# A change to a kernel

A Trainium2 kernel in Tile for eight cores. Each change is traced through the code before it is run; then its result is given, and at the end why.

## The inputs

From the reference program:

~~~python
kernel_name = 'mk_seq_postln_d1_jaxref_r8_549e9b'
_drawn_inputs = setup_float32
def setup_float32(seed: int=0):
    np.random.seed(seed)
    _w = jnp.asarray
    def _L0_attn_setup():
        import jax, jax.numpy as jnp
        import numpy as np
        HEAD_NUM = 16
        NEG_BIG = 1000000.0
        key = jax.random.key(0)
        ks = jax.random.split(key, 5)
        E = 128
        B, S = (1, 512)
        x = jax.random.normal(ks[0], (B, S, E), dtype=jnp.float32)
        W1 = jax.random.normal(ks[1], (E, 3 * E), dtype=jnp.float32) * (1.0 / np.sqrt(E))
        b1 = jax.random.normal(ks[2], (3 * E,), dtype=jnp.float32) * 0.02
        Wp = jax.random.normal(ks[3], (E, E), dtype=jnp.float32) * (1.0 / np.sqrt(E))
        bp = jax.random.normal(ks[4], (E,), dtype=jnp.float32) * 0.02
        return {'x': x, 'W1': W1, 'b1': b1, 'Wp': Wp, 'bp': bp}
    _L0_attn_in = _L0_attn_setup()
    def _L0_ffn_setup():
        import jax, jax.numpy as jnp
        import numpy as np
        DIM = 128
        def _reference_tuple_inner(x, W_r, W_k, W_v, mu_r, mu_k):
            B, T, C = x.shape
            x_prev = jnp.concatenate([jnp.zeros((B, 1, C), x.dtype), x[:, :-1, :]], axis=1)
            xr = mu_r * x + (1.0 - mu_r) * x_prev
            xk = mu_k * x + (1.0 - mu_k) * x_prev
            r = jax.nn.sigmoid(jnp.einsum('btc,dc->btd', xr, W_r))
            k = jnp.einsum('btc,dc->btd', xk, W_k)
            k_act = jnp.square(jax.nn.relu(k))
            out = r * jnp.einsum('btc,dc->btd', k_act, W_v)
            new_state = x[:, -1, :]
            return (out, new_state)
        key = jax.random.key(0)
        ks = jax.random.split(key, 6)
        B, T, C = (8, 256, DIM)
        x = jax.random.normal(ks[0], (B, T, C), dtype=jnp.float32)
        s = 1.0 / np.sqrt(C)
        W_r = jax.random.uniform(ks[1], (C, C), jnp.float32, -s, s)
        W_k = jax.random.uniform(ks[2], (C, C), jnp.float32, -s, s)
        W_v = jax.random.uniform(ks[3], (C, C), jnp.float32, -s, s)
        mu_r = jax.random.uniform(ks[4], (C,), jnp.float32)
        mu_k = jax.random.uniform(ks[5], (C,), jnp.float32)
        return {'x': x, 'W_r': W_r, 'W_k': W_k, 'W_v': W_v, 'mu_r': mu_r, 'mu_k': mu_k}
    _L0_ffn_in = _L0_ffn_setup()
    _d = {'L0_attn_x': _L0_attn_in['x'], 'L0_attn_W1': _L0_attn_in['W1'], 'L0_attn_b1': _L0_attn_in['b1'], 'L0_attn_Wp': _L0_attn_in['Wp'], 'L0_attn_bp': _L0_attn_in['bp'], 'L0_ffn_W_r': _L0_ffn_in['W_r'], 'L0_ffn_W_k': _L0_ffn_in['W_k'], 'L0_ffn_W_v': _L0_ffn_in['W_v'], 'L0_ffn_mu_r': _L0_ffn_in['mu_r'], 'L0_ffn_mu_k': _L0_ffn_in['mu_k']}
    _x0 = _d['L0_attn_x']
    _d['L0_attn_x'] = jax.random.normal(jax.random.fold_in(jax.random.key(0), 1), (16, 512, 128), dtype=_x0.dtype)
    del _x0
    return _d
def setup_float32(seed=0):
    import zlib
    import numpy as np
    out = dict(_drawn_inputs(seed))
    spreads = {}
    factors = {'L0_attn_b1': 3.065, 'L0_attn_bp': 2.784, 'L0_ffn_W_r': 3.182, 'L0_ffn_mu_r': 6.298}
    for name, (base, spread) in spreads.items():
        noise = np.random.default_rng([zlib.crc32(name.encode()), seed]).standard_normal(out[name].shape)
        drawn = base * np.exp(spread * noise) if base else spread * noise
        out[name] = jnp.asarray(drawn.astype(out[name].dtype))
    for name, factor in factors.items():
        out[name] = (out[name] * factor).astype(out[name].dtype)
    return out
def setup_inputs():
    return {k: jnp.asarray(v).astype(jnp.bfloat16) for k, v in setup_float32(0).items()}
~~~

## The kernel

This version passes the check below. Parts that the changes do not touch are left out, as marked.

~~~python
import concourse.bass as bass
from concourse import mybir
BF = mybir.dt.bfloat16
F32 = mybir.dt.float32
ALU = mybir.AluOpType
ACT = mybir.ActivationFunctionType
PSUM = bass.MemoryType.PSUM
def input_shard_spec():
    return {"L0_attn_x": (("core_a", "core_b", "hbm"), None, None)}
def kernel(tc, ins, outs):
    nc = tc.nc
    x, W1, b1 = ins["L0_attn_x"], ins["L0_attn_W1"], ins["L0_attn_b1"]
    Wp, bp = ins["L0_attn_Wp"], ins["L0_attn_bp"]
    W_r, W_k, W_v = ins["L0_ffn_W_r"], ins["L0_ffn_W_k"], ins["L0_ffn_W_v"]
    mu_r, mu_k = ins["L0_ffn_mu_r"], ins["L0_ffn_mu_k"]
    out = outs[0]
    out_v = out[:, :, :].rearrange("(r b) (t p two) f -> b t p r (two f)", b=2, p=64, two=2)
    B, T, NB, H = 2, 512, 4, 16
    E = mybir.EngineType
    ENG = {E.PE, E.Activation, E.DVE, E.Pool}
# ... lines 21 to 26 stand in the diff
        tc.tile_pool(name="work", bufs=3) as wp,
        tc.tile_pool(name="probs", bufs=20) as prp,
        tc.tile_pool(name="ps_s", bufs=2, space=PSUM) as ps_s,
        tc.tile_pool(name="ps_pv", bufs=2, space=PSUM) as ps_pv,
        tc.tile_pool(name="ps_t", bufs=2, space=PSUM) as ps_t,
    ):
        x_tok = cp.tile([128, NB, B, 128], BF, name="x_tok")
        xv = x[:, :, :].rearrange("b (t p) e -> t p b e", p=128)
        w1 = cp.tile([128, H, 3, 8], BF, name="w1")
        bias_b = [cp.tile([128, 1], BF, name=f"bias_b{k}") for k in range(2)]
        nc.sync.dma_start(out=x_tok[:, 0], in_=xv[0])
        nc.scalar.dma_start(out=w1[:].rearrange("p h s d -> p (h s d)"), in_=W1[:, :])
        b1v = b1.rearrange("(h s d) -> s h d", s=3, d=8)
        bias_row = cp.tile([1, H, 8], BF, name="bias_row")
        nc.sync.dma_start(out=bias_row[:], in_=b1v[0].unsqueeze(0))
        for t in range(1, NB):
            nc.sync.dma_start(out=x_tok[:, t], in_=xv[t])
            if t == 1:
                nc.sync.dma_start(out=bias_b[0][:], in_=b1v[0].unsqueeze(2))
        nc.sync.dma_start(out=bias_b[1][:], in_=b1v[2].unsqueeze(2))
# ... lines 47 to 57 left out
        if True:
            with tc.manual_schedule(engines=ENG):
                one = cp.tile([128, 1], BF, name="one")
                nc.vector.memset(one[:], 1.0)
                ones = one[:].broadcast_to([128, 128])
                zero = cp.tile([128, 1], BF, name="zero")
                nc.vector.memset(zero[:], 0.0)
                half = cp.tile([128, 1], BF, name="half")
                nc.vector.memset(half[:], -0.5)
                warm = cp.tile([1, 1], F32, name="warm")
                nc.scalar.activation(warm[:], one[0:1, :], ACT.Exp)
                ident = cp.tile([128, 128], BF, name="ident")
                nc.vector.memset(ident[:], 1.0)
                nc.gpsimd.affine_select(ident[:], ident[:], pattern=[[-1, 128]], compare_op=ALU.is_equal,
                                        fill=0.0, base=0, channel_multiplier=1)
# ... lines 73 to 75 left out
                nc.gpsimd.affine_select(hb[:], hb[:], pattern=[[-8, 16]], compare_op=ALU.is_ge,
                                        fill=0.0, base=0, channel_multiplier=1)
                nc.gpsimd.affine_select(hb[:], hb[:], pattern=[[8, 16]], compare_op=ALU.is_ge,
                                        fill=0.0, base=7, channel_multiplier=-1)
                nc.vector.tensor_reduce(out=hm[:], in_=hb[:].rearrange("p (g i) -> p i g", i=4),
                                        axis=mybir.AxisListType.X, op=ALU.add)
                hm8 = cp.tile([128, 8], F32, name="hm8")
                nc.vector.tensor_reduce(out=hm8[:], in_=hb[:].rearrange("p (g i) -> p i g", i=8),
                                        axis=mybir.AxisListType.X, op=ALU.add)
# ... lines 85 to 90 stand in the diff
                junk = cp.tile([128, 32], BF, name="junk")
                nhalf = cp.tile([128, 2], F32, name="nhalf")
                nc.vector.memset(nhalf[:], -0.5)
# ... lines 94 to 101 stand in the diff
                x1T = cp.tile([128, B, T + 2], BF, name="x1T")
                hx8 = cp.tile([128, 8, 128], BF, name="hx8")
                bpz = cp.tile([128, 128], BF, name="bpz")
                mu_f = cp.tile([128, 2, 2], F32, name="mu_f")
                wmix = cp.tile([128, 2, 2, 128], BF, name="wmix")
                wv_t = cp.tile([128, 128], BF, name="wv_t")
# ... lines 108 to 110 left out
                def task(eng, cost, deps, fn, prio, at=0, acquire=None, uses=(), wait=60):
                    k = len(tasks)
                    tasks.append(dict(eng=eng, cost=cost, deps=[d for d in deps if d is not None], fn=fn, prio=prio,
                                      at=at, acquire=acquire, uses=list(uses), wait=wait))
                    return k
                PE, AC, DV, PO, ALL = "PE", "AC", "DV", "PO", "ALL"
                HOP = {(PE, PE): 0, (PE, AC): 195, (PE, DV): 195, (DV, DV): 127, (DV, PE): 170, (DV, AC): 140,
                       (DV, PO): 155, (PO, DV): 75, (PO, PE): 125, (PO, PO): 75, (AC, PE): 130, (AC, PO): 175,
                       (AC, DV): 140, (AC, AC): 130, (PO, AC): 100, (PE, PO): 195}
                def arrange(bufs):
                    users = {}
                    for k, t in enumerate(tasks):
                        for key in t["uses"]:
                            users.setdefault(key, []).append(k)
                    end, free, rings, order = {}, {PE: 0, AC: 0, DV: 0, PO: 0, "FLAG": 0}, {r: [] for r in bufs}, []
                    engines = [PE, AC, DV, PO]
                    left = set(range(len(tasks)))
                    def start_of(k):
                        t = tasks[k]
                        if any(d not in end for d in t["deps"]):
                            return None
                        on = [] if t["eng"] == ALL else [t["eng"]]
                        s = max([t["at"]] + [free[e] for e in on] +
                                [end[d] + HOP.get((tasks[d]["eng"], t["eng"]), 0) for d in t["deps"]])
                        if t["acquire"]:
                            ring = rings[t["acquire"][0]]
                            if len(ring) >= bufs[t["acquire"][0]]:
                                for u in users[ring[-bufs[t["acquire"][0]]]]:
# ... lines 139 to 142 left out
                    def run(s, k):
                        t = tasks[k]
                        if t["acquire"]:
                            rings[t["acquire"][0]].append(t["acquire"][1])
                        end[k] = free[t["eng"]] = s + t["cost"]
                        order.append(k)
                        left.remove(k)
                    while left:
# ... lines 151 to 153 left out
                        s, k = min(((s, k) for s, k in ready if s <= first + tasks[k]["wait"]), key=lambda v: (tasks[v[1]]["prio"], v[1]))
                        t = tasks[k]
                        if t["eng"] == ALL:
                            end[k] = s
                            for e, cost in t["cost"].items():
                                free[e] = max(free[e], s) + cost
                            order.append(k)
# ... lines 161 to 164 left out
                slots = [(b, qb, kb, gp) for qb in range(NB) for b in range(B)
                         for kb in [qb] + list(range(qb)) for gp in range(2)]
                first_slot = {}
                gate = {k for k, (b, qb, kb, gp) in enumerate(slots) if (b, qb) == (0, 1)}
                for k, (b, qb, kb, gp) in enumerate(slots):
                    first_slot.setdefault((b, qb), k)
                def warm_up(out, n):
                    nc.tensor.matmul(out[:, 0:n], ones, half[:].broadcast_to([128, n]), start=True, stop=True)
                def warm_up0():
                    if "gps" in st:
                        return
                    if "warm" not in st:
                        st["warm"] = ps_pv.tile([128, 512], F32, name="pv", tag="pv")
                    warm_up(st["warm"], 128)
                for k in range(17):
                    task(PE, 107, [], warm_up0, 1000, at=2060 + 108 * k + (1200 if k > 8 else 0),
                         acquire=None if k else ("pv", "warm"), uses=[] if k else ["warm"])
                t_hx8 = task(PO, 1000, [], lambda: nc.gpsimd.tensor_copy(
# ... lines 183 to 200 stand in the diff
                    key = ("prep", t, b0)
                    copy = {AC: nc.scalar.copy, DV: nc.vector.tensor_copy}
                    def tr():
                        ps = st[key, "x"] = ps_t.tile([128, 8, 128], BF, name="ps_x", tag="t")
                        for b in range(n):
                            for i in range(nt):
                                nc.tensor.transpose(ps[:, b * nt + i], x_tok[:, t + i, b0 + b], ident[:])
                    a = task(PE, 107 * m, [], tr, x_pr, at=arrive, acquire=("t", (key, "x")))
                    a = task(x_on, 65 + 66 * m + (60 if x_on == AC else 0), [a] + list(x_after), lambda: copy[x_on](
                        xs, st[key, "x"][:, 0:m].rearrange("p (b t) c -> p b (t c)", b=n)), x_pr, uses=[(key, "x")])
                    w = st.get("wqk")
                    if w is None:
                        w = st["wqk"] = task(DV, 150, [a], wqk_regroup, pr, at=3000)
                    two = m == 4
                    def mm(name, parts):
                        if t:
                            st[key, name] = ps_t.tile([128, 512], F32, name="ps_qk", tag="t")
                        ps = st[key, name]
# ... lines 219 to 221 left out
                    def bias_mm():
                        st[key, "q"] = (ps_pv.tile([128, 512], F32, name="pv", tag="pv") if b0 else
                                        ps_t.tile([128, 512], F32, name="ps_qk", tag="t"))
                        nc.tensor.matmul(st[key, "q"][:, 0:128], bias_row[:].rearrange("p h d -> p (h d)"), one[0:1, :].broadcast_to([1, 128]),
                                         start=True, stop=False)
                    def got(i):
                        name, o = ("q", 0) if i == 0 else ("k", 0) if two else ("q", 256)
                        return st[key, name][:, o:o + m * 128].rearrange("p (b t) -> p b t", b=n)
                    bias = None
                    if t == 0:
                        bias = task(PE, 107, [], bias_mm, pr, at=3020 if b0 == 0 else 3500, acquire=("pv" if b0 else "t", (key, "q")))
                    mq = mk = task(PE, 100 * m + 100 * m * (not two) + 110 * (t == 0), [a, w, bias],
                                   lambda: mm("q", [0] if two else [0, 1]), pr, acquire=("t", (key, "q")) if t else None,
                                   wait=60 if t or b0 else 250)
                    if two:
                        mk = task(PE, 100 * m, [a, w], lambda: mm("k", [1]), pr, acquire=("t", (key, "k")))
                    def evac(i, dst):
                        if t == 0:
                            nc.vector.tensor_scalar(dst, got(i), CLAMP, -CLAMP, op0=ALU.min, op1=ALU.max)
                        elif i == 0:
                            nc.vector.tensor_scalar(dst, got(i), bias_b[0][:], None, op0=ALU.add)
                        else:
                            nc.vector.tensor_copy(dst, got(i))
                    q = task(DV, 90 + 133 * m, [mq] + list(qk_after), lambda: evac(0, qs), pr, uses=[(key, "q")])
                    k = task(DV, 65 + 133 * m, [mk] + list(qk_after), lambda: evac(1, ks), pr, uses=[(key, "k" if two else "q")])
# ... lines 247 to 275 stand in the diff
                            nc.vector.tensor_reduce(out=mx[:, i, :, min(t, 2)], in_=src[:, :, t * 128:(t + nt) * 128],
                                                    axis=A_X, op=ALU.max, apply_absolute_value=True)
                        if then:
                            then()
                    return task(DV, 130 + 534 * nt + (400 if then else 0), [d[b, t] for d in (T_QD, T_K) for b in range(B)],
                                reds, pr)
                def bound(dst, m):
# ... lines 283 to 293 stand in the diff
                    nc.vector.tensor_tensor(R["p"][:], mx[:, 0, :, 1], R["k"][:], ALU.mult)
                c0 = col_max(0, 1, -16)
# ... lines 296 to 304 stand in the diff
                    bound(st["gps"], st["g", 0]["p"])
                e = task(PE, 60, [e], h2, -13.9, acquire=("pv", "g"))
                def h3():
                    nc.vector.tensor_scalar(junk[:], st["gps"][:, 0:32], SAFE / SCALE, None, op0=ALU.is_le, op1=ALU.min,
                                            accum_out=sfl[:, 0:1])
                    nc.vector.tensor_scalar(sfl[:, 1:2], sfl[:, 0:1], SCALE, None, op0=ALU.mult)
                    nc.vector.tensor_scalar(qd[:, 1, 128:256], qd[:, 1, 128:256], sfl[:, 0:1], None, op0=ALU.mult)
                t_safe = task(DV, 520, [e], h3, -13.9, uses=["g"], wait=400)
                spread(1, 1, -12, [t_safe])
                def g0():
                    d = cp.tile([128, 2, B], F32, name="g_d")
                    nc.vector.tensor_scalar(d[:], mx[:, :, :, 0], CLAMP, 1e6, op0=ALU.is_ge, op1=ALU.mult)
                    nc.vector.tensor_tensor(mx[:, :, :, 0], mx[:, :, :, 0], d[:], ALU.add)
                t_d = task(DV, 270, [t_safe], g0, -11.9)
                def g1():
                    R = st["g", 3] = dict(m=cp.tile([128, 2, B], F32, name="g_m"), p=cp.tile([128, B], BF, name="g_p"))
                    nc.vector.tensor_reduce(out=R["m"][:], in_=mx[:], axis=mybir.AxisListType.X, op=ALU.max)
                    nc.vector.tensor_tensor(R["p"][:], R["m"][:, 0], R["m"][:, 1], ALU.mult)
                t_g = col_max(2, 2, -9, g1)
                tasks[t_g]["deps"] += [t_d, T_Q[1, 1]]
                def g2():
                    ps = st["gf"] = ps_t.tile([128, 512], F32, name="ps_g", tag="t")
                    bound(ps, st["g", 3]["p"])
                t_g = task(PE, 60, [t_g], g2, -20, acquire=("t", "gf"))
                t_g = task(DV, 170, [t_g], lambda: nc.vector.tensor_scalar(
                    junk[:], st["gf"][:, 0:32], SAFE / SCALE, None, op0=ALU.is_gt, op1=ALU.max, accum_out=flag[:]), -20, uses=["gf"], wait=400)
# ... lines 331 to 339 stand in the diff
                    nc.tensor.matmul(ps[0:1, 0:128], one[0:1, :], bp_row[:], start=False, stop=True)
                t_bp = task(PE, 400, [t_if], bpmm, 10, acquire=("t", "bp"))
                t_bp = task(DV, 198, [t_bp, t_c2], lambda: nc.vector.tensor_copy(bpz[0:1], st["bp"][0:1, 0:128]), 10,
                            uses=["bp"])
                def mus():
                    nc.vector.tensor_copy(mu_f[:, :, 0], mu_col[:])
                    nc.vector.tensor_scalar(mu_f[:, :, 1], mu_col[:], -1.0, 1.0, op0=ALU.mult, op1=ALU.add)
                t_mu = task(DV, 140, [], mus, 12, at=22000)
                def wtr():
                    ps = st["w"] = ps_t.tile([128, 8, 128], BF, name="ps_w", tag="t")
                    for k in range(3):
                        nc.tensor.transpose(ps[:, k], wf_raw[:, k], ident[:])
                t_w = task(PE, 250, [t_if], wtr, 12, acquire=("t", "w"))
                T_W = []
                for k in range(2):
                    for c in range(2):
                        T_W.append(task(DV, 192, [t_w, t_mu], lambda k=k, c=c: nc.vector.tensor_scalar(
                            wmix[:, k, c], st["w"][:, k], mu_f[:, k, c:c + 1], None, op0=ALU.mult), 12, uses=["w"]))
                T_W.append(task(DV, 131, [t_w], lambda: nc.vector.tensor_scalar(
                    wv_t[:], st["w"][:, 2], 0.5, None, op0=ALU.mult), 12, uses=["w"]))
                live_s, live_p, live_pv = {}, {}, {}
# ... lines 361 to 393 stand in the diff
                    start = kb == qb and gp == 0 and b == b0
                    if start:
                        st["bank"] = ps_pv.tile([128, 512], F32, name="pv", tag="pv")
                        st["pv", b0, qb] = live_pv[b0, qb] = st["bank"][:, 0:288].rearrange("p (b h d) -> p b h d", b=B, d=9)
                    live_p.pop(k)
# ... lines 399 to 407 stand in the diff
                    if st.get("bank") is not None:
                        nc.tensor.matmul(st["bank"][:, 320:448], zero[:].broadcast_to([128, 128]),
                                         zero[:].broadcast_to([128, 128]), start=False, stop=False, skip_group_check=True)
                for k in range(130):
                    task(PE, 66, [], filler, 1000, at=10000 + 290 * k)
                def tail(last_pv, b0, n, qb, pr):
                    bs = slice(b0, b0 + n)
                    key = ("tail", b0, qb)
                    R = {}
                    def new(name, shape, dt, **kw):
                        R[name] = wp.tile(shape, dt, name=name, tag=name, **kw)
                        return R[name]
                    def new_ps(name, shape, dt):
                        R[name] = ps_t.tile(shape, dt, name="ps_" + name, tag="t")
                        return R[name]
                    pv = lambda: st["pv", b0, qb][:, bs]
                    t = task(DV, 65 + 100 * n, [last_pv, t_if], lambda: nc.vector.reciprocal(
                        new("rec", [128, n, H], F32)[:], pv()[:, :, :, 8]), pr, uses=[("pv", b0, qb)])
                    t = task(DV, 69 + 133 * n, [t], lambda: nc.vector.tensor_tensor(
                        new("a", [128, n, H, 8], BF)[:], pv()[:, :, :, 0:8],
                        R["rec"][:].unsqueeze(3).broadcast_to([128, n, H, 8]), ALU.mult), pr, uses=[("pv", b0, qb)])
                    def tr_a():
                        ps = new_ps("aT", [128, 8, 128], BF)
                        for b in range(n):
                            nc.tensor.transpose(ps[:, b], R["a"][:, b].rearrange("p h d -> p (h d)"), ident[:])
                    t = task(PE, 70 * n, [t], tr_a, pr, acquire=("t", (key, 1)))
# ... lines 434 to 436 left out
                    t = task(DV, 65 + 67 * n, [t], ev_a, pr, uses=[(key, 1)])
                    def proj():
                        ps = new_ps("1", [128, 4, 128], F32)
                        for b in range(n):
                            nc.tensor.matmul(ps[:, b], xT[:, b0 + b, qb * 128:(qb + 1) * 128], ident[:], start=True, stop=False)
                            nc.tensor.matmul(ps[:, b], ones, bpz[:], start=False, stop=False)
# ... lines 443 to 486 left out
                    t = task(PE, 300 * n, [t] + before + T_W, ffn1, pr, acquire=("t", (key, 4)))
                    kr = task(DV, 65 + 133 * n, [t], lambda: nc.vector.tensor_scalar(
                        new("kr", [128, n, 128], BF)[:], R["2"][:, 0, 0:n], 0.0, None, op0=ALU.max), pr, uses=[(key, 4)])
                    th = task(AC, 50 + 107 * n, [t, kr], lambda: nc.scalar.activation(
                        new("th", [128, n, 128], BF)[:], R["2"][:, 1, 0:n], ACT.Tanh, scale=0.5), pr - 1, uses=[(key, 4)])
                    ka = task(DV, 69 + 67 * n, [kr], lambda: nc.vector.tensor_tensor(
                        new("ka", [128, n, 128], BF)[:], R["kr"][:], R["kr"][:], ALU.mult), pr)
# ... lines 494 to 497 left out
                    t = task(PE, 70 * n, [ka], ffn2, pr, acquire=("t", (key, 5)))
                    t = task(DV, 69 + 133 * n, [t, th], lambda: nc.vector.scalar_tensor_tensor(
                        new("u", [128, n, 128], F32)[:], R["th"][:], 1.0, R["3"][:, 0:n], op0=ALU.add, op1=ALU.mult), pr,
                        uses=[(key, 5)])
                    t = task(DV, 69 + 133 * n, [t], lambda: nc.vector.tensor_tensor(
                        new("s2", [128, n, 128], F32)[:], R["u"][:], R["x1"][:], ALU.add), pr)
                    t = ln(t, lambda: R["s2"], "n", [])
                    ts = []
                    for b in range(n):
# ... lines 507 to 510 left out
                        ts.append(task(DV, 256, [t], ap2, pr))
                    def send():
                        k = qb + (b0 if n == 1 else 0)
# ... lines 514 to 516 left out
                                                           repeat="R (p two) f -> S p R two f",
                                                           sizes={"two": 2})
                        st["cc"].wait_inc(st["cc"].sems[k], 16 * n, acquire=[ev[:]])
                        for b in range(n):
                            nc.sync.dma_start(out=out_v[b0 + b][qb], in_=ev[:, :, b].rearrange("p r two f -> p r (two f)"))
                    task(PO, 300, ts, send, pr)
# ... lines 523 to 540 stand in the diff
                order = arrange({"s": 2, "t": 2, "p": 20, "pv": 2})
                cut = order.index(t_if)
                for k in order[:cut]:
                    tasks[k]["fn"]()
                def exact_attention():
                    for p in live_p.values():
                        nc.gpsimd.memset(p[:], 1.0)
                    for pv in live_pv.values():
                        nc.vector.memset(pv[:], 1.0)
                    nc.vector.tensor_copy(hbf[:], hb[:])
                    a_s = cp.tile([128, B, NB, 128], BF, name="a_s")
                    qf = cp.tile([128, B, T], BF, name="qf")
                    kf = cp.tile([128, B, T], BF, name="kf")
                    vf = cp.tile([128, B, NB, H, 8], BF, name="vf")
                    for b in range(B):
                        ps = ps_t.tile([128, 512], F32, name="f_q0", tag="t")
                        nc.tensor.matmul(ps[:], wqk[:, 0], xT[:, b], start=True, stop=True)
                        nc.vector.tensor_scalar(qf[:, b], ps[:], bias_b[0][:], SCALE, op0=ALU.add, op1=ALU.mult)
                        ps = ps_t.tile([128, 512], F32, name="f_k0", tag="t")
                        nc.tensor.matmul(ps[:], wqk[:, 1], xT[:, b], start=True, stop=True)
                        nc.vector.tensor_copy(kf[:, b], ps[:])
                        ps = ps_t.tile([128, NB, H, 8], F32, name="f_v0", tag="t")
                        for t in range(NB):
                            nc.tensor.matmul(ps[:, t], xT[:, b, t * 128:t * 128 + 128], w1[:, :, 2, :], start=True, stop=True)
                        nc.vector.tensor_copy(vf[:, b], ps[:])
                    with tc.For_i(0, H) as h:
                        for b in range(B):
                            qh = wp.tile([128, T], BF, name="f_q", tag="f_q")
                            nc.vector.tensor_scalar(qh[:], qf[:, b], hbf[:, bass.ds(h, 1)], None, op0=ALU.mult)
                            for qb in range(NB):
                                w = (qb + 1) * 128
                                ps = ps_t.tile([128, 512], F32, name="f_s", tag="t")
# ... lines 573 to 575 left out
                                nc.gpsimd.affine_select(sm[:, 0:w], sm[:, 0:w], pattern=[[-1, w]], compare_op=ALU.is_ge,
                                                        fill=-1e6, base=128 * qb, channel_multiplier=1)
# ... lines 578 to 581 left out
                                nc.scalar.activation(e[:, 0:w], sm[:, 0:w], ACT.Exp, bias=nm[:], accum_out=l[:])
                                ps = ps_t.tile([128, 8, 128], BF, name="f_t", tag="t")
                                for kb in range(qb + 1):
                                    nc.tensor.transpose(ps[:, kb], e[:, kb * 128:(kb + 1) * 128], ident[:])
                                eT = wp.tile([128, NB, 128], BF, name="f_eT", tag="f_eT")
                                nc.vector.tensor_copy(eT[:, 0:qb + 1], ps[:, 0:qb + 1])
                                ps = ps_t.tile([128, 512], F32, name="f_o", tag="t")
                                for kb in range(qb + 1):
                                    nc.tensor.matmul(ps[:, 0:8], eT[:, kb], vf[:, b, kb, bass.ds(h, 1), :],
                                                     start=kb == 0, stop=kb == qb)
                                nc.vector.reciprocal(l[:], l[:])
                                nc.vector.tensor_scalar(a_s[:, b, qb, bass.ds(h * 8, 8)], ps[:, 0:8], l[:], None, op0=ALU.mult)
                    for b in range(B):
                        for qb in range(NB):
                            ps = ps_t.tile([128, 8, 128], BF, name="f_at", tag="t")
                            nc.tensor.transpose(ps[:, 0], a_s[:, b, qb], ident[:])
                            aT = wp.tile([128, 128], BF, name="f_aT", tag="f_aT")
                            nc.vector.tensor_scalar(aT[:], ps[:, 0], bias_b[1][:], None, op0=ALU.add)
                            ps = ps_t.tile([128, 512], F32, name="f_p", tag="t")
                            nc.tensor.matmul(ps[:, 0:128], wp_sb[:], aT[:], start=True, stop=True)
                            xs = xT[:, b, qb * 128:qb * 128 + 128]
# ... lines 603 to 608 stand in the diff
                    exact_attention()
                with tc.collective(replica_groups=[list(range(8))], sems=5, shared_outs=[e[:] for e in every]) as cc:
                    st["cc"] = cc
                    for k in order[cut + 1:]:
                        tasks[k]["fn"]()
~~~

## The check

Each version is built for the chip and then run in the instruction-level simulator with its race detector on. The run must end, and the outputs must be finite and agree with the reference within bounds. A version can fail by a data race, a semaphore race, a deadlock, NaN or inf, wrong values, a read of memory that it has not written, or a refusal by the build. The simulator fills memory that was never written with NaN and refuses most reads of bytes that still belong to an earlier tile. Tile gives a tile its slot at its first write; tiles of one tag take their slots in the order in which the code first writes them, while other ready work may be reordered; a deadlock over slots is found when the kernel is built.

## Change 1, to the kernel above

~~~diff
--- before.py
+++ after.py
@@ -21,6 +21,7 @@
     SAFE = 60.0
     CLAMP = 6.25
     SCALE = float(8.0 ** -0.5)
+    NEG = -1e6
     EPS = 1e-5
     with (
         tc.tile_pool(name="const", bufs=1) as cp,
@@ -85,6 +86,19 @@
                 hm4 = cp.tile([128, 4, 128], BF, name="hm4")
                 nc.gpsimd.tensor_copy(hm4[:], hm[:].unsqueeze(2).broadcast_to([128, 4, 128]))
                 hbf = cp.tile([128, 16], F32, name="hbf")
+                pm = cp.tile([128, 8, 2], F32, name="pm")
+                nc.vector.memset(pm[:], 0.0)
+                nc.vector.memset(pm[0:64, :, 0], 1.0)
+                nc.vector.memset(pm[64:128, :, 1], 1.0)
+                neg = cp.tile([128, 64], BF, name="neg")
+                neg0 = cp.tile([128, 192], BF, name="neg0")
+                nc.vector.memset(neg[:], 0.0)
+                nc.vector.memset(neg0[:], -64.0)
+                for m_ in (neg0[:].rearrange("p (e q) -> p e q", q=64)[:, 0:3:2], neg[:].unsqueeze(1)):
+                    for hf in range(2):
+                        ms = m_[64 * hf:64 * hf + 64]
+                        nc.gpsimd.affine_select(ms, ms, pattern=[[0, ms.shape[1]], [1, 64]], compare_op=ALU.is_ge, fill=NEG, base=0,
+                                                channel_multiplier=-1)
                 mx = cp.tile([128, 2, B, 3], F32, name="mx")
                 sfl = cp.tile([128, 2], F32, name="sfl")
                 flag = cp.tile([128, 1], F32, name="flag")
@@ -94,8 +108,9 @@
                 xT = cp.tile([128, B, T], BF, name="xT")
                 qd = cp.tile([128, B, T], BF, name="qd")
                 kT = cp.tile([128, B, T], BF, name="kT")
-                q4 = cp.tile([128, B, 4, 128], BF, name="q4")
                 q8 = cp.tile([128, B, NB, 8, 128], BF, name="q8")
+                kd = cp.tile([128, B, NB, 2, 4, 64], BF, name="kd")
+                vd = cp.tile([128, B, NB, 2, H, 9], BF, name="vd")
                 qz = cp.tile([128, B, H, 128], BF, name="qz")
                 hx = cp.tile([128, 16, 128], BF, name="hx")
                 vt = cp.tile([128, B, NB, H, 9], BF, name="vt")
@@ -183,18 +198,20 @@
                     hx8[:], hm8[:].unsqueeze(2).broadcast_to([128, 8, 128])), -50, at=2800)
                 def consts2():
                     nc.gpsimd.memset(vt[:, :, :, :, 8:9], 1.0)
+                    nc.gpsimd.tensor_copy(vd[:, :, :, :, :, 8].rearrange("p b t a h -> p (b t a) h"),
+                                          pm[:].rearrange("p i e -> p (i e)").unsqueeze(1).broadcast_to([128, 16, 16]))
                     nc.gpsimd.memset(x1T[:, :, 0:2], 0.0)
                     nc.gpsimd.memset(bpz[:], 0.0)
-                t_c2 = task(PO, 750, [t_hx8], consts2, -50)
+                t_c2 = task(PO, 1100, [t_hx8], consts2, -50)
                 t_hx = task(PO, 1830, [t_c2], lambda: nc.gpsimd.tensor_copy(
                     hx[:], hb[:].unsqueeze(2).broadcast_to([128, 16, 128])), -50)
                 def wqk_regroup():
                     nc.vector.tensor_copy(wqk[:].rearrange("p s (h d) -> p s h d", d=8),
                                           w1[:, :, 0:2, :].rearrange("p h s d -> p s h d"))
-                T_K, T_Q, T_V, T_QD = {}, {}, {}, {}
+                T_K, T_Q, T_V, T_QD, T_KD, T_VD = {}, {}, {}, {}, {}, {}
                 V_MM = []
                 A_X = mybir.AxisListType.X
-                def prep(t, nt, b0, n, arrive, x_on, x_pr, pr, v_pr, x_after=(), qk_after=()):
+                def prep(t, nt, b0, n, arrive, x_on, x_pr, pr, x_after=(), qk_after=()):
                     lo, hi, m = t * 128, (t + nt) * 128, n * nt
                     bs = slice(b0, b0 + n)
                     xs, qs, ks = xT[:, bs, lo:hi], qd[:, bs, lo:hi], kT[:, bs, lo:hi]
@@ -247,29 +264,47 @@
                     for b in range(b0, b0 + n):
                         for i in range(t, t + nt):
                             T_K[b, i], T_QD[b, i] = k, q
+                    V_MM.append((key, t, nt, b0, n, a))
+                def prep_v(key, t, nt, b0, n, a, pr_t, pr_d, v_after):
+                    bs = slice(b0, b0 + n)
                     def vmm():
-                        ps = st[key, "v"] = ps_t.tile([128, B, 2, H, 8], F32, name="ps_v", tag="t")
-                        for b in range(n):
-                            for i in range(nt):
-                                nc.tensor.matmul(ps[:, b, i], xT[:, b0 + b, lo + i * 128:lo + i * 128 + 128],
-                                                 w1[:, :, 2, :], start=True, stop=True)
-                    V_MM.append((key, t, nt, b0, n, vmm, a, v_pr))
-                def prep_v(key, t, nt, b0, n, vmm, a, v_pr, v_after):
-                    m = n * nt
-                    bs = slice(b0, b0 + n)
-                    v = task(PE, 100 * m, [a] + list(v_after), vmm, v_pr, acquire=("t", (key, "v")))
-                    v = task(DV, 65 + 133 * m, [v, t_c2], lambda: nc.vector.tensor_copy(
-                        vt[:, bs, t:t + nt, :, 0:8], st[key, "v"][:, 0:n, 0:nt]), v_pr, uses=[(key, "v")])
+                        ps = st[key, "v"] = ps_t.tile([128, B, H, 8], F32, name="ps_v", tag="t")
+                        for b in range(n):
+                            nc.tensor.matmul(ps[:, b], xT[:, b0 + b, t * 128:t * 128 + 128], w1[:, :, 2, :], start=True, stop=True)
+                    v = task(PE, 60 * n, [a] + list(v_after), vmm, pr_t, acquire=("t", (key, "v")))
+                    v = task(DV, 65 + 133 * n, [v, t_c2], lambda: nc.vector.tensor_copy(
+                        vt[:, bs, t, :, 0:8], st[key, "v"][:, 0:n]), pr_t, uses=[(key, "v")])
                     for b in range(b0, b0 + n):
-                        for i in range(t, t + nt):
-                            T_V[b, i] = v
+                        T_V[b, t] = v
+                    for tt in range(t, t + nt):
+                        def vmmd(tt=tt):
+                            ps = st[key, "vd", tt] = ps_t.tile([128, B, 2, H, 8], F32, name="ps_v", tag="t")
+                            for b in range(n):
+                                for hf in range(2):
+                                    o = tt * 128 + hf * 64
+                                    for e in range(2):
+                                        nc.tensor.matmul(ps[64 * e:64 * e + 64, b, hf], xT[:, b0 + b, o:o + 64], w1[:, :, 2, :],
+                                                         start=True, stop=True)
+                        def vevd(tt=tt):
+                            for b in range(n):
+                                nc.vector.tensor_tensor(
+                                    vd[:, b0 + b, tt, :, :, 0:8], st[key, "vd", tt][:, b],
+                                    pm[:].rearrange("p i e -> p (i e)").unsqueeze(1).unsqueeze(3).broadcast_to([128, 2, 16, 8]), ALU.mult)
+                        v = task(PE, 220 * n, [a] + list(v_after), vmmd, pr_d + 8 * (tt - t), acquire=("t", (key, "vd", tt)))
+                        v = task(DV, 335 * n, [v, t_c2], vevd, pr_d + 8 * (tt - t), uses=[(key, "vd", tt)])
+                        for b in range(b0, b0 + n):
+                            T_VD[b, tt] = v
                 def spread(t, b, pr, deps=()):
                     blk = slice(t * 128, t * 128 + 128)
                     n, dst, mask_, on, cost = (
-                        (4, q4[:, b], hm4, None, 335), (8, q8[:, b, t], hx8, t_hx8, 602), (16, qz[:, b], hx, t_hx, 1135),
-                        (8, q8[:, b, t], hx8, t_hx8, 602))[t]
+                        (16, qz[:, b], hx, t_hx, 1135) if t == 2 else (8, q8[:, b, t], hx8, t_hx8, 602))
                     T_Q[b, t] = task(DV, cost, [T_QD[b, t], on] + list(deps), lambda: nc.vector.tensor_tensor(
                         dst, qd[:, b, blk].unsqueeze(1).broadcast_to([128, n, 128]), mask_[:], ALU.mult), pr)
+                def spread_k(t, b, pr, deps=()):
+                    eng, e, cost = (PO, nc.gpsimd, 560) if t else (DV, nc.vector, 335)
+                    T_KD[b, t] = task(eng, cost, [T_K[b, t]] + list(deps), lambda: e.tensor_tensor(
+                        kd[:, b, t], kT[:, b, t * 128:t * 128 + 128].rearrange("p (a k) -> p a k", a=2).unsqueeze(2).broadcast_to([128, 2, 4, 64]),
+                        hm4[:, :, 0:64].unsqueeze(1).broadcast_to([128, 2, 4, 64]), ALU.mult), pr)
                 def col_max(t, nt, pr, then=None):
                     def reds():
                         for i, src in enumerate((qd, kT)):
@@ -283,11 +318,13 @@
                     for b in range(B):
                         nc.tensor.matmul(dst[:, 16 * b:16 * b + 16], m[:, b:b + 1].broadcast_to([128, 128]), hb[:],
                                          start=True, stop=True)
-                prep(0, 1, 0, 1, 2500, DV, -20, -20, -5)
-                spread(0, 0, -19.9)
-                prep(0, 1, 1, 1, 2580, DV, -19, -19, -5)
-                spread(0, 1, -18)
-                prep(1, 1, 0, 2, 4000, AC, -17, -17, -3)
+                prep(0, 1, 0, 1, 2500, DV, -20, -20)
+                spread_k(0, 0, -19.9)
+                prep(0, 1, 1, 1, 2580, DV, -19, -19)
+                spread_k(0, 1, -18)
+                prep(1, 1, 0, 2, 4000, AC, -17, -17)
+                spread_k(1, 0, -16)
+                spread_k(1, 1, -15.9)
                 def h1():
                     R = st["g", 0] = dict(k=cp.tile([128, B], F32, name="h_k"), p=cp.tile([128, B], BF, name="h_p"))
                     nc.vector.tensor_tensor(R["k"][:], mx[:, 1, :, 0], mx[:, 1, :, 1], ALU.max)
@@ -296,9 +333,9 @@
                 c1 = col_max(1, 1, -15, h1)
                 tasks[c1]["deps"].append(c0)
                 spread(1, 0, -13.8, [c1])
-                for v in V_MM:
-                    prep_v(*v, [c1])
-                prep(2, 2, 0, 2, 5500, DV, -13, -10, 9, [T_Q[0, 1]], [T_Q[0, 1]])
+                for v in V_MM[:2]:
+                    prep_v(*v, -11.5, -12, [c1])
+                prep(2, 2, 0, 2, 5500, DV, -13, -10, [T_Q[0, 1]], [T_Q[0, 1]])
                 e = c1
                 def h2():
                     st["gps"] = ps_pv.tile([128, 512], F32, name="pv", tag="pv")
@@ -331,9 +368,12 @@
                 for t in (2, 3):
                     for b in range(B):
                         spread(t, b, first_slot[b, t] - 20, [t_g])
-                prep_v(*V_MM[-1], [t_g])
-                t_flag = task("FLAG", 400, [t_g], lambda: None, -20)
+                    for b in range(B):
+                        spread_k(t, b, first_slot[b, t] - 20, [t_g])
+                t_flag = task("FLAG", 400, [t_g] + [d[b, 0] for d in (T_V, T_VD) for b in range(B)], lambda: None, -20)
                 t_if = task(ALL, {PE: 1000, AC: 450, DV: 600, PO: 1200}, [t_flag], None, -20)
+                prep_v(*V_MM[2], 6, -3, [t_if])
+                prep_v(*V_MM[3], 16, 9, [t_if])
                 def bpmm():
                     ps = st["bp"] = ps_t.tile([128, 512], F32, name="ps_bp", tag="t")
                     nc.tensor.matmul(ps[0:1, 0:128], bias_b[1][:], wp_sb[:], start=True, stop=False)
@@ -361,33 +401,50 @@
                 def shift(k):
                     s = st["s", k] = live_s[k] = ps_s.tile([128, 2, 512], F32, name="s", tag="s")
                     for gg in range(2):
-                        nc.tensor.matmul(s[:, gg], ones, half[:].broadcast_to([128, 512]), start=True, stop=False)
+                        nc.tensor.matmul(s[:, gg, 0:384], ident[:], neg0[:].unsqueeze(1).broadcast_to([128, 2, 192]),
+                                         start=True, stop=False, skip_group_check=True)
+                def diag_scores(k):
+                    b, qb, kb, gp = slots[k]
+                    if qb:
+                        for gg in range(2):
+                            o = st["s", k][:, gg, 0:384].rearrange("p (i e q) -> p i e q", i=2, q=64)[:, :, 0:3:2]
+                            nc.tensor.matmul(o, ident[:], neg[:].unsqueeze(1).unsqueeze(1).broadcast_to([128, 2, 2, 64]),
+                                             start=True, stop=False, skip_group_check=True)
+                    for i in range(2):
+                        for hf in range(2):
+                            for gg in range(2):
+                                g, o = 2 * gp + gg, 192 * i + 128 * hf
+                                r = slice(32 * g, 32 * g + 32)
+                                nc.tensor.matmul(st["s", k][:, gg, o:o + 128 - 64 * hf], kd[r, b, qb, hf, 2 * i:2 * i + 2],
+                                                 qd[r, b, qb * 128 + 64 * hf:qb * 128 + 128],
+                                                 start=False, stop=True, skip_group_check=True)
                 def scores(k):
                     b, qb, kb, gp = slots[k]
                     if qb:
                         st["s", k] = live_s[k] = ps_s.tile([128, 2, 512], F32, name="s", tag="s")
+                    if kb == qb:
+                        return diag_scores(k)
                     s = st["s", k]
                     kk = kT[:, b, kb * 128:kb * 128 + 128]
                     if qb == 1 and b == 0:
                         warm_up(s[:, 1], 512)
                     for gg in range(2):
                         g = 2 * gp + gg
-                        if qb == 0:
-                            r = slice(32 * g, 32 * g + 32)
-                            nc.tensor.matmul(s[:, gg], kk[r], q4[r, b], start=False, stop=True)
-                        elif qb == 2:
+                        if qb == 2:
                             nc.tensor.matmul(s[:, gg], kk, qz[:, b, 4 * g:4 * g + 4], start=True, stop=True)
                         else:
                             r = slice(64 * gg, 64 * gg + 64)
                             nc.tensor.matmul(s[:, gg], kk[r], q8[r, b, qb, 4 * gp:4 * gp + 4], start=True, stop=True)
                 def expo(k):
+                    b, qb, kb, gp = slots[k]
                     live_s.pop(k)
-                    p = st["p", k] = live_p[k] = prp.tile([128, 8, 128], BF, name="p", tag="p")
-                    nc.scalar.activation(p[:], st["s", k][:], ACT.Exp, scale=sfl[:, 1:2] if k in gate else SCALE)
-                def mask(k):
-                    p = st["p", k]
-                    nc.gpsimd.affine_select(p[:], p[:], pattern=[[0, 8], [1, 128]], compare_op=ALU.is_ge,
-                                            fill=0.0, base=0, channel_multiplier=-1)
+                    p = live_p[k] = prp.tile([128, 8, 128], BF, name="p", tag="p")
+                    st["p", k] = p[:]
+                    n = 384 if kb == qb else 512
+                    if kb == qb:
+                        st["p", k] = p[:, 0:6].rearrange("p i q -> p (i q)").rearrange("p (i q) -> p i q", q=192)
+                    nc.scalar.activation(p[:].rearrange("p i q -> p (i q)")[:, 0:2 * n].rearrange("p (a q) -> p a q", a=2),
+                                         st["s", k][:, :, 0:n], ACT.Exp, scale=sfl[:, 1:2] if k in gate else SCALE)
                 def pvmm(k):
                     b, qb, kb, gp = slots[k]
                     b0 = b if qb == NB - 1 else 0
@@ -399,9 +456,13 @@
                     pv, p = st["pv", b0, qb], st["p", k]
                     last = gp == 1 and kb == (qb - 1 if qb else 0)
                     for i in range(8):
-                        h = 8 * (i // 4) + 4 * gp + i % 4 if qb in (1, 3) else 8 * gp + i
-                        nc.tensor.matmul(pv[:, b, h], p[:, i], vt[:, b, kb, h], start=start and i == 0,
-                                         stop=last, skip_group_check=True)
+                        if kb == qb:
+                            h, hf = 8 * gp + 2 * (i % 4), i // 4
+                            nc.tensor.matmul(pv[64 * hf:128, b, h:h + 2], p[:, i % 4, 128 * hf:192 - 64 * (not hf)], vd[:, b, qb, hf, h:h + 2],
+                                             start=start and i == 0, stop=last, skip_group_check=True)
+                        else:
+                            h = 8 * (i // 4) + 4 * gp + i % 4 if qb in (1, 3) else 8 * gp + i
+                            nc.tensor.matmul(pv[:, b, h], p[:, i], vt[:, b, kb, h], start=False, stop=last, skip_group_check=True)
                     if last and (b == 1 or qb == NB - 1):
                         st["bank"] = None
                 def filler():
@@ -523,18 +584,20 @@
                 prev_exp = prev_pv = None
                 for k, (b, qb, kb, gp) in enumerate(slots):
                     ring = ("s", ("s", k))
-                    deps = [T_Q[b, qb], T_K[b, kb], T_K[b, qb], t_if if qb > 1 else None]
+                    diag = kb == qb
+                    deps = ([T_QD[b, qb], T_KD[b, qb], t_safe if (b, qb) == (1, 1) else None] if diag else
+                            [T_Q[b, qb], T_K[b, kb]]) + [t_if if qb > 1 else None]
                     if qb == 0:
-                        deps.append(task(PE, 850 if k < 2 else 430, [], lambda k=k: shift(k), -30 if k < 2 else k - 20.5, at=350, acquire=ring))
-                    sc = task(PE, 330 if qb == 0 else 640 if (b, qb) == (0, 1) else 540 if qb == 2 else 385, deps, lambda k=k: scores(k), k - (20 if k < 12 else 6), wait=80,
+                        deps.append(task(PE, 650 if k < 2 else 325, [], lambda k=k: shift(k),
+                                         -30 if k < 2 else k - 20.5, at=350, acquire=ring))
+                    cost = (300 if qb == 0 else 400) if diag else 640 if (b, qb) == (0, 1) else 540 if qb == 2 else 385
+                    sc = task(PE, cost, deps, lambda k=k: scores(k), k - (20 if k < 12 else 6), wait=80,
                               acquire=ring if qb else None)
-                    prev_exp = task(AC, 997 if k in gate else 904, [sc, t_safe if k in gate else None], lambda k=k: expo(k), k - 4, uses=[("s", k)], acquire=("p", ("p", k)))
+                    prev_exp = task(AC, (997 if k in gate else 904) - 213 * diag, [sc, t_safe if k in gate else None], lambda k=k: expo(k), k - 4, uses=[("s", k)], acquire=("p", ("p", k)))
                     e = prev_exp
-                    if kb == qb:
-                        e = task(PO, 1033, [e], lambda k=k: mask(k), k - 3)
                     b0 = b if qb == NB - 1 else 0
                     start = kb == qb and gp == 0 and b == b0
-                    prev_pv = task(PE, 200, [e, prev_pv, T_V[b, kb]], lambda k=k: pvmm(k), k, uses=[("p", k)],
+                    prev_pv = task(PE, 200, [e, prev_pv, T_VD[b, qb] if diag else T_V[b, kb]], lambda k=k: pvmm(k), k, uses=[("p", k)],
                                    acquire=("pv", ("pv", b0, qb)) if start else None)
                     if gp == 1 and kb == (qb - 1 if qb else 0) and (b == 1 or qb == NB - 1):
                         tail(prev_pv, b0, 1 if qb == NB - 1 else 2, qb, k - 12)
@@ -603,6 +666,7 @@
                             nc.vector.tensor_tensor(xs, ps[:, 0:128], xs, ALU.add)
                     nc.gpsimd.memset(wp_sb[:], 0.0)
                     nc.gpsimd.memset(kT[:], 0.0)
+                    nc.gpsimd.memset(kd[:], 0.0)
                 unsafe = nc.values_load(flag[0:1, 0:1].bitcast(mybir.dt.int32), engines=[E.PE, E.Activation, E.DVE, E.Pool, E.SP], min_val=0, max_val=0x3F800000,
                                         skip_runtime_bounds_check_because="the flag is the result of a comparison, 0.0 or 1.0")
                 with tc.If(unsafe > 0, preferred_fallthrough_block=False):
~~~

### Trace

1. The diff, hunk by hunk.
   - `NEG = -1e6`.
   - Constants: `pm` [128,8,2] F32, `neg` [128,64], `neg0` [128,192]; two halves of `affine_select` on each of the last two.
   - `q4` removed; `kd` [128,2,4,2,4,64] and `vd` [128,2,4,2,16,9] added.
   - `consts2` writes column 8 of `vd`. `T_KD`, `T_VD` are new.
   - `prep_v` is rewritten: `vt` for block `t` only, `vd` for every block, PSUM tag "t". `spread(0)` is removed and `spread_k` added.
   - Call sites: V of blocks 1 to 3 moves behind `t_if`; the flag waits for V of block 0.
   - `shift`, `diag_scores`, `expo`, `pvmm`: diagonal blocks use 384 columns per bank; the Pool `mask` is removed.
   - The slot loop gets new deps; the exact branch clears `kd`.

2. Layout of a diagonal score bank. The stationary operand is `kd[r, b, qb, hf, 2 * i:2 * i + 2]`, [32, 2, 64], so output rows are (head parity e, key within half hf). Columns `o = 192 * i + 128 * hf`, width `128 - 64 * hf`: for i=0, 0:128 and 128:192; for i=1, 192:320 and 320:384. All 384 columns are covered once. The head is 4g+2i+e with g=2gp+gg, so 8gp+4gg+2i+e. Row group `r` is 32 partitions and `hm4` leaves one head of four in each stationary column group, so the product holds that head only.

3. Is the causal mask right? Columns 0:64 of each 192 are early queries against early keys, 64:128 late queries against early keys (all allowed), 128:192 late against late. `[:, 0:3:2]` selects sub-blocks 0 and 2, and the select keeps q − channel ≥ 0. Each `ms` is 64 partitions, so with the channel counted from the operand's first partition the test is q ≥ key in both halves. The Trainium skill does not say how the channel is counted for an operand starting at partition 64. The two separate calls with `base=0` only make sense with a count from the operand's start; this stays a small residue of doubt.

4. Do the written-bits give the right sums? For qb=0, `shift` writes 0:384 with `start=True` through `ident`, so −64 or NEG. The old `ones` times −0.5 over 128 rows also gave −64. Scores with `start=False` add to it. For qb=1..3, `neg` goes with `start=True` only into sub-blocks 0 and 2. The Trainium skill (PSUM page) states that such a start clears the bits of the whole bank in the written quadrants and sets them only on addressed columns. So the scores add in sub-blocks 0 and 2 and overwrite in sub-block 1. No stale column is read: `expo` reads `[:, :, 0:n]` with n=384.

5. Different row tiles into one bank? Bank gg receives only row tile 2gp+gg after the full-height `ident` matmul. The loop alternates gg, hence banks, so two 32-row tiles never meet in one bank. The PSUM page names that pair as the hazard; here it is absent.

6. `expo` and `pvmm`. The diagonal output is flat 0:768 of `p`, viewed as [128, 4, 192], with index 2gg+i. `h = 8 * gp + 2 * (i % 4)` gives 8gp+4gg+2i, matching step 2. For hf=0 columns 0:128 write partitions 0:128; for hf=1 columns 128:192 write `pv[64:128]`, M=64. First trip i=0: `start` clears the bank, then i=1..3 overwrite clear columns. Trips i=4..7 find set bits on quadrants 2 and 3 and add. Last trip i=7: h=8gp+6, two heads, in range. For b=1 the columns are still clear, so they overwrite. The off-diagonal path has `start=False` always; the diagonal comes first in the slot list, so that agrees.

7. `vd`. `vmmd` writes partitions 64e..64e+63 with V of half hf; the 2048-byte tile is one bank. All 128 partitions are written before `vevd` reads. `pm` keeps even heads on rows 0:64 and odd heads on 64:128, matching (e, key). Column 8 comes from `pm` as [128,16,16]; (b t a) merges at step 144, so the denominator sums the right half. `vevd` has one PSUM input and one SBUF input, legal on VectorE. Nothing on Pool touches PSUM: `spread_k` reads `kT` and `hm4`, both SBUF.

8. Is `vt[:, :, 3]` missing? `prep_v(*V_MM[3], ...)` writes `vt` at t=2 only. Off-diagonal kb runs over `range(qb)`, at most 2, and the diagonal uses `T_VD[b, qb]`. Block 3 of `vt` values is never read, nor is `T_V[b, 3]` looked up. `V_MM[:2]` are the two block-0 entries, [2] is block 1, [3] is blocks 2 and 3: four `prep` calls, four entries.

9. Scaling of queries. `h3` multiplies `qd[:, 1, 128:256]` in place. Diagonal slot (1,1) now reads `qd` directly rather than a spread copy; its dep list holds `t_safe if (b, qb) == (1, 1)`. Slot (0,1) reads unscaled `qd` and takes `sfl[:, 1:2]` in `expo`, gated by `t_safe`. Blocks 2 and 3 have `t_if`. This closes.

10. Slots and deadlock.
    - Ring "p": before `t_if` only k=0..11 can run, 12 of 20 buffers, even with `pvmm(4)` waiting on V behind `t_if`.
    - Ring "s": shifts 2 and 3 have priorities −18.5 and −17.5, ahead of slot 4 at −16; scores need no second "s" tile.
    - Ring "pv": "g" needs only earlier short-lived users. `("pv",0,1)` starts after `t_if`, as the tail that frees `("pv",0,0)` does; that tail does not wait on the later one.
    - Ring "t": `v` and each `vd` are separate acquisitions, each freed by one DV task.
    - The flag waits on `T_V`, `T_VD` of block 0, which wait on `c1` and `t_c2`; no cycle. The body of the ready check is left out.

11. Names and the exact branch. `st["p", k]` is now an access pattern while `live_p` keeps the tile, so `memset(p[:], 1.0)` is legal. `kd` is zeroed with `kT`; later `spread_k` from a zero `kT` gives zero. The diagonal of a row is never fully masked, so the denominator stays positive. `T_Q[b, 0]` has no remaining printed reader. With an unsafe `sfl` of 0, NEG·0 is 0: finite.

12. Space: `kd` 8192 + `vd` 4608 + small 576 − `q4` 2048, about 11 KiB per partition. The printed large tiles (`probs` 40 KiB, `q8` 16 KiB, `qz` 8 KiB) leave wide room; the full total cannot be formed. PSUM tags are unchanged: 4 + 2 + 2 banks.

13. Weighing. No step ends in a fault. The riskiest new access is the partly initialised bank for qb>0, closed by `start=True` on sub-blocks 0 and 2 with `start=False` scores over all 384 columns. Next is the `qd` read in slot (1,1), closed by its `t_safe` dep. The remaining doubts are the channel count in step 3 and unprinted scheduler lines. The forecast is a pass.

Verdict before the run: it passes the check (chance of passing: 84 in 100).

### Result

The version passed the check.

## Why change 1 passed

A near version deadlocked:

~~~text
concourse.bass_interp.DeadlockException: Deadlock detected!
Tile f_q0_512 (needed by I-497, BassTileConditionalBlock from kernel.py::679) is waiting for a slot of tag 't' of pool 'ps_t' (bufs=2); all of that tag's slots are held by ps_v_474, ps_v_487.
If the tiles on a line above must be live at the same time, raise bufs= for their tag or give some of them another tag.
Core 0, ins I-796, InstRemoteDMABroadcastHostgenTriggerAnt from kernel.py::681 deadlocked waiting for instruction I-497, BassTileConditionalBlock from kernel.py::679 to start in instruction I-796
[cut]
~~~

From that version to this one (the hunks that bear on the fault; 7 others are left out):

~~~diff
--- before.py
+++ after.py
@@ -335,6 +334,6 @@
                 tasks[c1]["deps"].append(c0)
                 spread(1, 0, -13.8, [c1])
-                for v in V_MM:
-                    prep_v(*v, -4 if v[1] == 0 else 6, -5 if v[1] == 0 else -3, [c1])
+                for v in V_MM[:2]:
+                    prep_v(*v, -11.5, -12, [c1])
                 prep(2, 2, 0, 2, 5500, DV, -13, -10, [T_Q[0, 1]], [T_Q[0, 1]])
                 e = c1
@@ -372,7 +371,8 @@
                     for b in range(B):
                         spread_k(t, b, first_slot[b, t] - 20, [t_g])
-                prep_v(*V_MM[-1], 16, 9, [t_g])
-                t_flag = task("FLAG", 400, [t_g], lambda: None, -20)
+                t_flag = task("FLAG", 400, [t_g] + [d[b, 0] for d in (T_V, T_VD) for b in range(B)], lambda: None, -20)
                 t_if = task(ALL, {PE: 1000, AC: 450, DV: 600, PO: 1200}, [t_flag], None, -20)
+                prep_v(*V_MM[2], 6, -3, [t_if])
+                prep_v(*V_MM[3], 16, 9, [t_if])
                 def bpmm():
                     ps = st["bp"] = ps_t.tile([128, 512], F32, name="ps_bp", tag="t")
~~~

The place where it could most easily have broken is PSUM tag "t", which has two slots: `exact_attention` inside the `If` first writes its own "t" tiles (`f_q0`, `f_k0`, `f_s` and others). Any "t" tile whose matmul is issued before `t_if` and whose evacuation comes after it keeps its slot across the `If`.

The near version's message shows this. `f_q0_512`, needed by the conditional block, waits for a slot of 't' with bufs=2, and both slots are held by `ps_v_474` and `ps_v_487`. There `prep_v` ran with `[c1]` for three entries and `[t_g]` for the last, while `t_flag` waited only on `[t_g]`. Nothing made a V evacuation precede the flag. Which V blocks the two tiles hold is not named.

In this version `t_flag` waits on `[d[b, 0] for d in (T_V, T_VD) for b in range(B)]`, which are DV evacuations, and blocks 1 to 3 get `[t_if]`. The other printed "t" users before the flag are drained through `col_max`, which waits on the `T_QD` and `T_K` evacuations, and through the `gf` reader. The rule comes from the message and the code.

Before change 1 the flag also waited only on `[t_g]`, with one V tile per `prep_v`. Only the arranged order can have protected it there; no printed dependency does.

The trace in hindsight. The forecast was right. Step 10 decided it, and only in part: it notes that the flag waits on `T_V` and `T_VD` of block 0 and finds "no cycle", but it never asks which "t" tiles stay live across the `If`, where `exact_attention` needs the same two slots. Step 13 accordingly ranks the score bank as riskiest and leaves this place out. Recounted: 12 pre-flag slots, priorities −18.5, −17.5 and −16, 384 columns, and 8192 + 4608 + 576 − 2048 = 11328 bytes all hold. Step 10 also leans on the left-out ready check. The pass settles step 3's channel count for the simulator; a chip run is not run.

To carry over. When PSUM work is moved near a Tile `If`, list each tile of a tag in which the arm first writes its own tiles and, unless the tag has enough free slots for them, check that its last reader comes before the branch, best as a dependency of it, or that its first write comes after it.
